# A change to a kernel

A Trainium2 kernel in raw Bass. Each change is traced through the code before it is run; then its result is given, and at the end why.

## The inputs

From the reference program:

~~~python
kernel_name = 'mk_cond_resid_d4_seqx_r4_e2dbf8'
~~~

The reference program's inputs, by name, type and shape:

~~~text
x: float32 [64, 64, 512]
itok_B_1_198: int32 [64]
itok_Bx257_0_4111: int32 [64, 257]
itok_B_37_3939: int32 [64]
itok_B_0_15: int32 [64]
itok_B_0_6: int32 [64]
L0_cond_weights: float32 [200, 64, 64]
L1_cond_Wq: float32 [512, 512]
L1_cond_Wk: float32 [256, 512]
L1_cond_Wv: float32 [256, 512]
L1_cond_Wo: float32 [512, 512]
L1_cond_q_norm_scale: float32 [64]
L1_cond_k_norm_scale: float32 [64]
L1_cond_k_blocks: float32 [4112, 4, 16, 64]
L1_cond_v_blocks: float32 [4112, 4, 16, 64]
L2_cond_W: float32 [16, 512, 512]
L2_cond_b: float32 [16, 512]
L3_cond_W: float32 [512, 512]
L3_cond_A: float32 [8, 16, 512]
L3_cond_Bm: float32 [8, 512, 16]
L3_cond_scalings: float32 [8]
~~~

## The kernel

This version passes the check below. Parts that the changes do not touch are left out, as marked.

~~~python
from contextlib import ExitStack
import concourse.bass as bass
from concourse import mybir
F32 = mybir.dt.float32
I32 = mybir.dt.int32
F32R = mybir.dt.float32r
ALU = mybir.AluOpType
ACT = mybir.ActivationFunctionType
AXX = mybir.AxisListType.X
NB, T, D = 64, 64, 512
PAIRS = NB // 2
P = 128
KC = D // P
H, G, HD = 8, 4, 64
GP = G // 2
BLOCK, NBLK, NPOOL = 16, 257, 4112
# ... lines 17 to 19 left out
SLOTS = 21
SPAN = SLOTS * BLOCK
CH = SPAN // 3
# ... lines 23 to 27 left out
MASKW = SPAN + A_MAX
BIG = float(1 << 17)
NEG = -1e30
KVW = 2 * G * HD
# ... lines 32 to 37 left out
class Pair:
    def __init__(self, i, par):
        self.i, self.par, self.n = i, par, i * 2 + par
    def move(self, by):
        return Pair(self.i + (self.par + by) // 2, (self.par + by) % 2)
def at(tile, per_tile, i):
    return tile * per_tile + (i + 1)
def wait(eng, sem, value):
    if isinstance(value, int) and value <= 0:
        return
    eng.wait_ge(sem, value)
def wait_all(eng, passed, *pairs):
    for sem, value in pairs:
        wait(eng, sem, value)
    eng.sem_inc(passed, 1)
def exact_products(mm, out, pairs, start, stop):
    todo = [(l, r) for lh, ll, rh, rl in pairs for l, r in ((lh, rh), (lh, rl), (ll, rh))]
    for i, (l, r) in enumerate(todo):
        last = mm(out, l, r, start=start and i == 0, stop=stop and i == len(todo) - 1)
    return last
def build(nc, t, out):
    ctx = ExitStack()
    with ctx:
# ... lines 61 to 64 left out
        bank = [ctx.enter_context(nc.psum_tensor(f"bank{i}", [P, 512], F32)) for i in range(8)]
# ... lines 66 to 137 left out
        with pa:
# ... lines 139 to 150 left out
            QK = sa("QK", [P, H + G, HD])
            SQ = sa("SQ", [P, H + G, HD])
            RT = sa("RT", [P, H + G, HD])
            SW = sa("SW", [P, H + G, HD])
            KVR = sa("KVR", [P, KVW])
            QR = sa("QR", [P, H, HD])
# ... lines 157 to 161 left out
            tab1 = sa("tab1", [P, 2, PAIRS, HD])
            tab2 = sa("tab2", [P, 2, PAIRS, HD])
            inv = sa("inv", [P, HD // 2])
            nsc = sa("nsc", [P, 2, HD])
            nscn = sa("nscn", [P, 2, HD])
# ... lines 167 to 169 left out
            trig = sa("trig", [P, 5, PAIRS, HD // 2])
# ... lines 171 to 208 left out
            has, oldi, newi = (flat[:, 3 * MR + i * SPAN:3 * MR + (i + 1) * SPAN] for i in range(3))
# ... lines 210 to 239 left out
            def _(dve):
# ... lines 241 to 251 left out
                step(v.tensor_scalar(pos[:, :], kvb[:, :], pmf[:, 0:1], None, ALU.add))
                step(v.tensor_tensor(ang[:, :, :], pos[:, :].unsqueeze(2).to_broadcast([P, PAIRS, HD // 2]),
                                     inv[:, :].unsqueeze(1).to_broadcast([P, PAIRS, HD // 2]), ALU.mult))
                both = (0, 0.0), (1, 0.25)
                def each(ins_of):
                    for k, turn in both:
                        n[0] += 1
                        ins_of(k, turn).then_inc(s_prep, 1)
                    dve.wait_ge(s_prep, n[0])
                each(lambda k, turn: v.tensor_scalar(trk[:, k], ang[:, :, :], 1.0 / (2 * PI), turn, ALU.mult, ALU.add))
                each(lambda k, turn: v.tensor_scalar(trk[:, k], trk[:, k], MAGIC, MAGIC, ALU.add, ALU.subtract))
                each(lambda k, turn: v.scalar_tensor_tensor(tr[:, k], trk[:, k], -C1, ang[:, :, :], ALU.mult, ALU.add))
                each(lambda k, turn: v.scalar_tensor_tensor(tr[:, k], trk[:, k], -C2, tr[:, k], ALU.mult, ALU.add))
                each(lambda k, turn: v.tensor_scalar(tr[:, k], tr[:, k], turn * 2 * PI, 3.1415925, ALU.add, ALU.min))
                each(lambda k, turn: v.tensor_scalar(tr[:, k], tr[:, k], -3.1415925, None, ALU.max))
                v.tensor_scalar(nsc[:, :, :], nsc[:, :, :], 1.0, None, ALU.add).then_inc(s_arg, 1)
                dve.wait_ge(s_arg, 1)
                step(v.tensor_scalar(nscn[:, :, :], nsc[:, :, :], -1.0, None, ALU.mult))
                def tables(a, b):
                    hh = HD // 2
                    for q in range(2):
# ... lines 273 to 275 left out
                        v.tensor_tensor(tab1[:, q, a:b, hh:HD], trk[:, 1, a:b], w(nsc, hh), ALU.mult)
                        v.tensor_tensor(tab2[:, q, a:b, 0:hh], trk[:, 0, a:b], w(nsc, 0), ALU.mult)
                        step(v.tensor_tensor(tab2[:, q, a:b, hh:HD], trk[:, 0, a:b], w(nscn, hh), ALU.mult))
                def indices():
                    dve.wait_ge(s_wq, KC)
                    for i_, f_, j_, g_ in ((kvi, kvf, ti, slot0), (kri, krf, kr2, kr3)):
                        step(v.tensor_copy(f_[:, :], i_[:, :]))
                        yield
                        step(v.tensor_scalar(j_[:, :], f_[:, :], float(1 - WINDOW), 0.0, ALU.add, ALU.max))
# ... lines 285 to 293 left out
                    step(v.scalar_tensor_tensor(rw[:, :], slotw[:, :], -float(BLOCK), kvf[:, :], ALU.mult, ALU.add))
# ... lines 295 to 297 left out
                    step(v.tensor_scalar(moff[:, :], krf[:, :], float(A_MAX), None, ALU.add))
# ... lines 299 to 303 left out
                    step(v.tensor_scalar(sl21[:, :], f257[:, 0:SLOTS], slot0[:, 0:1], None, ALU.add))
                    yield
                    step(v.tensor_scalar(sl5[:, :], f257[:, 0:WSLOTS], slotw[:, 0:1], None, ALU.add))
# ... lines 307 to 325 left out
                    step(v.scalar_tensor_tensor(c80[:, :, :].rearrange("p a b -> p (a b)"), u80[:, :], bcf[:, 0:1],
                                                v80[:, :], ALU.add, ALU.mult))
# ... lines 328 to 346 left out
                    step(v.scalar_tensor_tensor(phys[:, :, :], tab21[:, :].unsqueeze(2).to_broadcast([NB, SLOTS, BLOCK]),
                                                float(BLOCK), io, ALU.mult, ALU.add))
                    yield
                    dve.wait_ge(s_lw, 1)
                    lw = bank[6][0:NB, 0:SPAN]
                    step(v.tensor_scalar(has[:, :], lw, 0.0, BIG, ALU.is_gt, ALU.mult))
                    yield
                    step(v.tensor_tensor(oldi[:, :], has[:, :], phys[:, :, :].rearrange("p a b -> p (a b)"), ALU.add))
# ... lines 355 to 357 left out
                    step(v.scalar_tensor_tensor(newi[:, :], lw, -1.0, has[:, :], ALU.add, ALU.add), "idx")
# ... lines 359 to 376 left out
                def first(q):
                    dve.wait_ge(s_xin, at(q, 16, 15))
                    dve.wait_ge(s_l0, at(q, 1, 0))
                    wait(dve, s_x1o, 16 * q)
                    wait(dve, s_xtp, q)
                    v.tensor_tensor(X1[:, :], bank[0][:, :], X[:, :], ALU.add).then_inc(s_x1, 1)
# ... lines 383 to 388 left out
                def rotated(p, a, b, q, which):
                    dst, tab = ((RT, tab1), (SW, tab2))[which - 1]
                    v.tensor_tensor(dst[:, a:b, :], QK[:, a:b, :],
                                    tab[:, q, bass.ds(p, 1), :].to_broadcast([P, b - a, HD]),
                                    ALU.mult).then_inc(s_rope, 1)
                def body(p):
                    if has_pair(p):
                        dve.wait_ge(s_qe, at(p, 1, 0))
                        wait(dve, s_sum, p)
                        rotated(p, 0, H, 0, 2)
                        wait(dve, s_qr, p)
# ... lines 400 to 407 left out
                    v.tensor_reduce(ss[:, :], SQ[:, :, :], AXX, ALU.add).then_inc(s_rope, 1)
                    dve.wait_ge(s_rope, at(p, R, R - 1))
                    v.tensor_scalar(var[:, :], ss[:, :], 1.0 / HD, EPS, ALU.mult, ALU.add).then_inc(s_var, 1)
# ... lines 411 to 414 left out
                def split(high, low, raw):
                    return v.tensor_tensor(low, raw, high.bitcast(F32), ALU.subtract)
# ... lines 417 to 430 left out
                def late_low(i):
                    def run():
                        dve.wait_ge(s_wlh, i + 1)
                        part = slice(i * 1024, (i + 1) * 1024)
                        split(wlh[:, part], wll[:, part], wlr[:, part]).then_inc(s_wl, 1)
                        if i == 4:
                            dve.wait_ge(s_wlh, 6)
                            low = slice(32, 32 + E)
# ... lines 439 to 448 left out
            def _(sp):
# ... lines 450 to 465 left out
                def blocks(q):
                    numbers = [sp.value_load(cond[0:1, bass.ds(q * 2 + half, 1)], min_val=0, max_val=S0 - 1)
                               for half in range(2)]
                    wait(sp, s_l0, q)
                    for half, number in enumerate(numbers):
                        part = slice(half * T, (half + 1) * T)
# ... lines 472 to 531 left out
            def _(pool):
# ... lines 533 to 554 left out
                def body(p):
                    if not has_pair(p):
                        return
                    hh = HD // 2
                    g = nc.gpsimd
                    pool.wait_ge(s_rope, at(p, 5, 3))
                    g.tensor_tensor(RT[:, :, 0:hh], RT[:, :, 0:hh], SW[:, :, hh:HD], ALU.add).then_inc(s_rsum, 1)
                    pool.wait_ge(s_rsum, at(p, 1, 0))
                    g.tensor_tensor(RT[:, :, hh:HD], RT[:, :, hh:HD], SW[:, :, 0:hh], ALU.add).then_inc(s_sum, 1)
                    pool.wait_ge(s_sum, at(p, 1, 0))
                    pool.wait_ge(s_ri, at(p, 1, 0))
                    wait(pool, s_qtp, p)
                    wait(pool, s_kvo, 16 * p)
                    g.tensor_tensor(QR[:, :, :], RT[:, 0:H, :], ri[:, 0:H].unsqueeze(2).to_broadcast([P, H, HD]),
                                    ALU.mult)
                    g.tensor_tensor(KVR[:, 0:G * HD].rearrange("p (g d) -> p g d", g=G), RT[:, H:H + G, :],
                                    ri[:, H:H + G].unsqueeze(2).to_broadcast([P, G, HD]),
# ... lines 572 to 574 left out
            def _(act):
                def copy(dst, src):
                    return nc.scalar.activation(dst, src, ACT.Copy)
                def turned(q):
                    act.wait_ge(s_xtp, at(q, 1, 0))
                    wait(act, s_kvps, q)
# ... lines 581 to 587 left out
                def late_high(i):
                    def run():
                        act.wait_ge(s_wlate, 16 * 7)
                        part = slice(i * 1024, (i + 1) * 1024)
# ... lines 592 to 595 left out
                def body(p):
                    if has_pair(p):
                        act.wait_ge(s_qps, at(p, 1, 0))
                        wait(act, s_rope, 5 * p)
# ... lines 600 to 603 left out
                        bk = bank[3][:, 0:G * HD].rearrange("p (g d) -> p g d", g=G)
# ... lines 605 to 608 left out
                    if has_pair(p - 1):
                        wait(act, s_qto, 16 * (p - 1))
# ... lines 611 to 613 left out
                    if has_pair(p):
                        act.wait_ge(s_var, at(p, 1, 0))
                        nc.scalar.activation(sd[:, :], var[:, :], ACT.Sqrt).then_inc(s_sd, 1)
                        wait(act, s_kvo, 16 * p)
                        copy(KVR[:, G * HD:KVW], bank[3][:, G * HD:KVW]).then_inc(s_ve, 1)
                bodies(act, body, {p: late_high(i) for i, p in enumerate((26, 27, 28, 29, 30))})
            @block.tensor
            def _(pe):
                mm = nc.tensor.matmul
                def counts():
                    pe.wait_ge(s_prep, PREP["later"])
                    for i2 in range(WSLOTS):
                        for i in range(WSLOTS):
                            last = mm(bank[5][0:NB, i2 * BLOCK:(i2 + 1) * BLOCK],
# ... lines 628 to 630 left out
                def writers():
                    pe.wait_ge(s_prep, PREP["uc"])
                    for m in range(SLOTS):
                        for i in range(WSLOTS):
                            last = mm(bank[6][0:NB, m * BLOCK:(m + 1) * BLOCK],
# ... lines 636 to 646 left out
                def l0(q):
                    pe.wait_ge(s_xin, at(q, 16, 15))
                    pe.wait_ge(s_bd, at(q, 32, 31))
                    wait(pe, s_x1, q)
                    mm(bank[0][:, :], bd[:, :], X[:, :], start=True, stop=True).then_inc(s_l0, 1)
                def xt(q):
                    pe.wait_ge(s_x1, at(q, 1, 0))
                    wait(pe, s_xt, q)
# ... lines 655 to 658 left out
                def body(p):
                    if has_pair(p):
                        pe.wait_ge(s_xt, at(p, 1, 0))
                        wait(pe, s_qe, p)
                        exact_products(mm, bank[2][:, :], [(XTH[:, k, :], XTL[:, k, :], wqh[:, k, 0:512],
                                                            wql[:, k, 0:512]) for k in range(KC)],
                                       True, True).then_inc(s_qps, 1)
                        wait(pe, s_ve, p)
                        exact_products(mm, bank[3][:, :], [(XTH[:, k, :], XTL[:, k, :], wqh[:, k, 512:1024],
# ... lines 668 to 673 left out
                    if has_pair(p - 1):
                        pe.wait_ge(s_qr, at(p - 1, 1, 0))
                        wait(pe, s_qt, p - 1)
# ... lines 677 to 688 left out
        with pb:
# ... lines 690 to 693 left out
            FM = [sbt(f"FM{i}", [P, SPAN]) for i in range(4)]
            QB = [sbt(f"QB{i}", [P, 2, KC, T]) for i in range(2)]
            KT = [sbt(f"KT{i}", [P, GP, SPAN]) for i in range(2)]
            SM = [sbt(f"SM{i}", [P, SPAN]) for i in range(2)]
            PR = [sbt(f"PR{i}", [P, SPAN]) for i in range(2)]
            PT = [sbt(f"PT{i}", [CH, NCH, P]) for i in range(2)]
            ON = [sbt(f"ON{i}", [P, G, HD]) for i in range(2)]
# ... lines 701 to 711 left out
            XB3 = sbt("XB3", [P, D])
            XO = sbt("XO", [P, D])
# ... lines 714 to 728 left out
            s_ost = sem("out_stored")
            s_ktp = sem("keys_turned")
            s_kt = sem("kt_ready")
            s_s = sem("scores_done")
            s_mx = sem("max_ready")
# ... lines 734 to 752 left out
            s_x3 = sem("x3_ready")
# ... lines 754 to 760 left out
            s_l3 = sem("l3_done")
            s_xo = sem("out_ready")
# ... lines 763 to 775 left out
            def _(pool):
                def body(pr, attention, dense, adapted):
                    if not attention:
# ... lines 779 to 782 left out
                    def held(b):
                        k, n = 2 * pr.par + b, p * 2 + b
# ... lines 785 to 790 left out
                                out=KV[k][:, c, :], out_offset=None, in_=t["pool"],
                                in_offset=bass.IndirectOffsetOnAxis(ap=idxs[k][:, c:c + 1], axis=0),
                                bounds_check=NPOOL * BLOCK - 1, oob_is_err=False).then_inc(s_old[k], 16)
                    def fresh(b):
                        k, n = 2 * pr.par + b, p * 2 + b
                        m0 = pool.value_load(moff[0:1, bass.ds(n, 1)], min_val=0, max_val=A_MAX)
                        wait_all(pool, s_pass_pool, (s_mx, used(b)))
                        nc.gpsimd.tensor_copy(FM[k][:, :], mask[:, bass.ds(m0, SPAN)]).then_inc(s_reg[k], 1)
                        wait_all(pool, s_pass_pool, (s_old[k], at(pr.i, 16 * NCH, 16 * NCH - 1)))
                        for c in range(NCH):
                            pool.indirect_dma_start(
                                out=KV[k][:, c, :], out_offset=None, in_=kv_d,
                                in_offset=bass.IndirectOffsetOnAxis(ap=idxs[k][:, NCH + c:NCH + c + 1], axis=0),
                                bounds_check=NB * T - 1, oob_is_err=False).then_inc(s_new[k], 16)
                    if isinstance(p, int) and p == 0:
                        held(0)
                        held(1)
                        fresh(0)
                        fresh(1)
                    else:
                        for b in range(2):
                            held(b)
                            fresh(b)
                bodies(pool, body)
            @block.sync
            def _(sp):
                def queries(pr):
                    wait(sp, s_s, 8 * (pr.n - 1))
                    sp.dma_start(QB[pr.par][:, :, :, :].rearrange("p b c t -> p (b c t)"),
                                 qt_d[bass.ds(pr.n, 1)]).then_inc(s_qin[pr.par], 16)
                def store(q):
                    sp.wait_ge(s_xo, at(q, 1, 0))
                    sp.dma_start(out_v[bass.ds(q, 1)], XO[:, :]).then_inc(s_ost, 16)
                queries(Pair(0, 0))
                def body(pr, attention, dense, adapted):
                    p = pr.n
                    def weights(b):
                        e = sp.value_load(eid[0:1, bass.ds(p * 2 + b, 1)], min_val=0, max_val=E - 1)
                        wait(sp, s_w2l[b], KC * p)
                        sp.dma_start(W2[b][:, :], w2_v[bass.ds(e, 1)]).then_inc(s_w2in[b], 16)
                    if isinstance(p, int) and p == 0:
                        sp.wait_ge(s_new[1], 16 * NCH)
                    if attention:
                        weights(0)
                    if adapted:
                        store(p - 2)
                    if not attention:
                        return
                    wait(sp, s_x2, p)
                    sp.dma_start(XB1[:, :], x1_d[bass.ds(p, 1)]).then_inc(s_x1in, 16)
                    if not last_pair(pr):
                        queries(pr.move(1))
                    weights(1)
                bodies(sp, body)
                sp.wait_ge(s_ost, 16 * PAIRS)
            @block.scalar
            def _(act):
                def copy(dst, src):
                    return nc.scalar.activation(dst, src, ACT.Copy)
                def keys(pr, b, gp):
                    act.wait_ge(s_ktp, at(pr.n, 4, 2 * b + gp))
                    copy(KT[b][:, gp, :], bank[4][:, 0:SPAN]).then_inc(s_kt, 1)
                def exp(p, u):
                    act.wait_ge(s_m, at(p, 8, u))
                    wait(act, s_ptp, p * 8 + u - 1)
                    nc.scalar.activation(PR[u % 2][:, :], SM[u % 2][:, :], ACT.Exp, bias=nb[:, u:u + 1],
                                         scale=SCALE, accum_out=rs[:, u:u + 1]).then_inc(s_e, 1)
                def probs(p, u):
                    act.wait_ge(s_ptp, at(p, 8, u))
                    wait(act, s_pv, p * 8 + u - 1)
                    copy(PT[u % 2][:, :, :].rearrange("p c t -> p (c t)"),
                         bank[2 + u % 2][0:CH, 0:NCH * P]).then_inc(s_pt, 1)
                def heads(p, b):
                    act.wait_ge(s_otp, at(p, 2, b))
                    copy(OTH[:, :, b, :], bank[4][:, 0:256].rearrange("p (c t) -> p c t", c=KC)).then_inc(s_oth, 1)
                def high(q, b, k):
                    if k == 0:
                        act.wait_ge(s_w2in[b], at(q, 16, 15))
                        wait(act, s_l2, 2 * q - 1 + b)
                    part = slice(k * D, (k + 1) * D)
# ... lines 871 to 921 stand in the diff
                keys(Pair(0, 0), 0, 1)
                bodies(act, body)
            @block.vector
            def _(dve):
                v = nc.vector
                v.memset(OHS[:, :, :].bitcast(F32), 0.0).then_inc(s_ohz, 1)
                dve.wait_ge(s_ohz, 1)
                def low(dst, exact, high):
                    return v.tensor_tensor(dst, exact, high.bitcast(F32), ALU.subtract)
                def masked(pr, u):
                    p, k = pr.n, 2 * pr.par + u // 4
                    wait_all(dve, s_pass_dve, (s_reg[k], at(pr.i, 2, 1)), (s_e, p * 8 + u - 1), (s_s, at(p, 8, u)))
                    v.tensor_tensor_reduce(out=SM[u % 2][:, :], in0=bank[u % 2][:, 0:SPAN], in1=FM[k][:, :],
                                           scale=1.0, scalar=-3e38, op0=ALU.add, op1=ALU.max,
                                           accum_out=mx[:, u:u + 1]).then_inc(s_mx, 1)
                    dve.wait_ge(s_mx, at(p, 8, u))
                    v.tensor_scalar(nb[:, u:u + 1], mx[:, u:u + 1], -SCALE, None, ALU.mult).then_inc(s_m, 1)
                def norm(p, b):
                    dve.wait_ge(s_e, at(p, 8, 4 * b + 3))
                    v.reciprocal(rinv[:, 4 * b:4 * b + 4], rs[:, 4 * b:4 * b + 4]).then_inc(s_rinv, 1)
                    dve.wait_ge(s_pv, at(p, 8, 4 * b + 3))
                    dve.wait_ge(s_rinv, at(p, 2, b))
                    v.tensor_tensor(ON[b][:, :, :], bank[5][:, 0:256].rearrange("p (g d) -> p g d", g=G),
                                    rinv[:, 4 * b:4 * b + 4].unsqueeze(2).to_broadcast([P, G, HD]),
                                    ALU.mult).then_inc(s_on, 1)
                def heads(p, b):
                    dve.wait_ge(s_oth, at(p, 2, b))
                    low(OTL[:, :, b, :], bank[4][:, 0:256].rearrange("p (c t) -> p c t", c=KC),
                        OTH[:, :, b, :]).then_inc(s_ot, 1)
                def lowest(q, b, k):
                    dve.wait_ge(s_w2h[b], at(q, KC, k))
                    part = slice(k * D, (k + 1) * D)
                    low(W2L[b][:, part], W2[b][:, part], W2H[b][:, part]).then_inc(s_w2l[b], 1)
                def x3(q, b):
                    rows = slice(b * T, (b + 1) * T)
                    dve.wait_ge(s_l2, at(q, 2, b))
                    v.tensor_tensor(XB3[rows, :], L2BANK[b][0:T, :], XB2[rows, :], ALU.add).then_inc(s_x3a, 1)
                    dve.wait_ge(s_x3a, at(q, 2, b))
                    v.tensor_tensor(XB3[rows, :], L2BANK[b][T:P, :], XB3[rows, :], ALU.add).then_inc(s_x3, 1)
                def body(pr, attention, dense, adapted):
# ... lines 962 to 979 stand in the diff
                                        adapt[:, bass.ds(r * 2, 2)].unsqueeze(2).to_broadcast([P, 2, T]),
                                        ALU.mult).then_inc(s_xam, 1)
                        xam = XAM[:, :, :].rearrange("p b t -> p (b t)")
                        dve.wait_ge(s_xam, at(r, 1, 0))
                        v.tensor_copy(XAH[:, :], xam).then_inc(s_xah, 1)
                        dve.wait_ge(s_xah, at(r, 1, 0))
# ... lines 986 to 1030 stand in the diff
            @block.tensor
            def _(pe):
                mm = nc.tensor.matmul
                wo_h, wo_l, w3_h, w3_l = late(wlh, "wo"), late(wll, "wo"), late(wlh, "w3"), late(wll, "w3")
                a_h, a_l, b_h, b_l = late(wlh, "a"), late(wll, "a"), late(wlh, "b"), late(wll, "b")
                def turn_x(tile, s_done):
                    for k in range(KC):
                        last = nc.tensor.transpose(bank[7][:, k * P:(k + 1) * P], tile[:, k * P:(k + 1) * P],
                                                   ident[:, :])
                    last.then_inc(s_done, 1)
                def keys(pr, b, gp):
                    k = 2 * pr.par + b
                    if gp == 0:
                        pe.wait_ge(s_new[k], at(pr.i, 16 * NCH, 16 * NCH - 1))
                    for c in range(NCH):
# ... lines 1046 to 1063 stand in the diff
                    for c in range(NCH):
                        last = nc.tensor.transpose(bank[2 + u % 2][0:CH, c * P:(c + 1) * P],
                                                   PR[u % 2][:, c * CH:(c + 1) * CH], ident[:, :])
                    last.then_inc(s_ptp, 1)
                def values(pr, u):
                    p, b, g = pr.n, u // 4, u % 4
                    pe.wait_ge(s_pt, at(p, 8, u))
                    if g == 0:
                        wait(pe, s_on, 2 * p + b)
                    for c in range(NCH):
                        last = mm(bank[5][:, g * HD:(g + 1) * HD], PT[u % 2][:, c, :],
                                  KV[2 * pr.par + b][:, c, (G + g) * HD:(G + g + 1) * HD],
                                  start=(c == 0), stop=(c == NCH - 1))
                    last.then_inc(s_pv, 1)
                def heads(p, b):
                    pe.wait_ge(s_on, at(p, 2, b))
                    for gp in range(GP):
                        last = nc.tensor.transpose(bank[4][:, gp * P:(gp + 1) * P],
                                                   ON[b][:, 2 * gp:2 * gp + 2, :].rearrange("p g d -> p (g d)"),
                                                   ident[:, :])
                    last.then_inc(s_otp, 1)
                def output(q):
                    pe.wait_ge(s_ot, at(q, 2, 1))
                    wait(pe, s_xo, q)
                    tok = [x[:, :, :, :].rearrange("p c b t -> p c (b t)") for x in (OTH, OTL)]
                    exact_products(mm, bank[6][:, :], [(tok[0][:, c, :], tok[1][:, c, :], wo_h[:, c, :], wo_l[:, c, :])
                                                       for c in range(KC)], True, True).then_inc(s_o, 1)
                def bias(q, b):
                    mm(L2BANK[b][:, :], OHS[:, b, :], bparts[:, :], start=True, stop=False)
                def expert(q, b):
                    if b == 0:
                        pe.wait_ge(s_oh, at(q, 2, 1))
                        bias(q, 1)
                        pe.wait_ge(s_xt2, at(q, 1, 0))
                        bias(q, 0)
                    for k in range(KC):
                        pe.wait_ge(s_w2l[b], at(q, KC, k))
                        for i, w in enumerate((W2H[b], W2L[b])):
                            last = mm(L2BANK[b][:, :], XT2[:, k, b, :, :].rearrange("p h t -> p (h t)"),
                                      w[:, k * D:(k + 1) * D], start=False, stop=(k == KC - 1 and i == 1))
                    last.then_inc(s_l2, 1)
                x3t = [(XTH3[:, k, :], XTL3[:, k, :]) for k in range(KC)]
                def dense3(a, b, start):
                    exact_products(mm, bank[6][:, :], [(*x3t[k], w3_h[:, k, :], w3_l[:, k, :]) for k in range(a, b)],
                                   start, False)
                def body(pr, attention, dense, adapted):
                    p, q, r = pr.n, pr.n - 1, pr.n - 2
                    before, more = pr.move(-1), attention and not last_pair(pr)
# ... lines 1112 to 1126 stand in the diff
                        keys(pr, 1, 0)
                    if adapted:
                        pe.wait_ge(s_xt3, at(r, 1, 0))
                        exact_products(mm, bank[7][:, 0:P], [(a_h[:, k, :], a_l[:, k, :], *x3t[k]) for k in range(KC)],
# ... lines 1131 to 1139 stand in the diff
                    if adapted:
                        dense3(2, KC, False)
                        pe.wait_ge(s_xal, at(r, 1, 0))
# ... lines 1143 to 1185 stand in the diff
                keys(Pair(0, 0), 0, 0)
                pe.wait_ge(s_kt, 1)
                keys(Pair(0, 0), 0, 1)
                bodies(pe, body)
def kernel(**inputs):
    import numpy as np
    import concourse.bacc as bacc
    from concourse.bass_utils import run_bass_kernel_spmd
    a = {k: np.asarray(v) for k, v in inputs.items()}
    cond, tab, kv = a["itok_B_1_198"], a["itok_Bx257_0_4111"], a["itok_B_37_3939"]
    ident, adapter = a["itok_B_0_15"], a["itok_B_0_6"]
    order = [4 * gp + 2 * g2 + j for gp in range(GP) for j in range(2) for g2 in range(2)]
    wq = a["L1_cond_Wq"].reshape(H, HD, D)[order].reshape(H * HD, D)
    wo = a["L1_cond_Wo"].reshape(D, H, HD)[:, order].reshape(D, H * HD)
    def rows(pool):
        return pool.transpose(0, 2, 1, 3).reshape(NPOOL * BLOCK, G * HD)
    half = HD // 2
    arrays = {
        "x": a["x"].reshape(NB * T, D),
        "w0": a["L0_cond_weights"].reshape(S0 * T, T),
        "cond": cond,
        "kv2": kv.reshape(PAIRS, 2).T,
        "kv": kv,
        "tab": tab,
        "id": ident,
        "ad": adapter,
        "scal": np.repeat(a["L3_cond_scalings"], RANK).reshape(P, 1),
        "inv": (np.float32(1.0) / np.float32(10000.0) ** (np.arange(half, dtype=np.float32) / np.float32(half))),
        "qs": a["L1_cond_q_norm_scale"],
        "ks": a["L1_cond_k_norm_scale"],
        "wqkv": np.concatenate([wq, a["L1_cond_Wk"], a["L1_cond_Wv"]]).T,
        "woT": wo.T,
        "pool": np.concatenate([rows(a["L1_cond_k_blocks"]), rows(a["L1_cond_v_blocks"])], axis=1),
        "w2": a["L2_cond_W"].reshape(E, KC, P, D).transpose(0, 2, 1, 3).reshape(E * P, KC * D),
        "b2": a["L2_cond_b"],
        "w3T": a["L3_cond_W"].T,
        "aT": a["L3_cond_A"].reshape(NA * RANK, D).T,
        "bT": a["L3_cond_Bm"].transpose(0, 2, 1).reshape(NA * RANK, D),
    }
    arrays = {k: np.ascontiguousarray(v) for k, v in arrays.items()}
    nc = bacc.Bacc("TRN2", target_bir_lowering=False, num_devices=1)
    t = {k: nc.dram_tensor(f"in_{k}", v.shape, mybir.dt.from_np(v.dtype), kind="ExternalInput").ap()
         for k, v in arrays.items()}
    out = nc.dram_tensor("out_dram", (NB * T, D), F32, kind="ExternalOutput").ap()
    build(nc, t, out)
    r = run_bass_kernel_spmd(nc, [{f"in_{k}": v for k, v in arrays.items()}], core_ids=[0])
    return r.results[0]["out_dram"].reshape(NB, T, D)
~~~

## The check

Each version is built for the chip and then run in the instruction-level simulator with its race detector on. The run must end, and the outputs must be finite and agree with the reference within bounds. A version can fail by a data race, a semaphore race, a deadlock, NaN or inf, wrong values, a read of memory that it has not written, or a refusal by the build. The simulator fills memory that was never written with NaN and refuses most reads of bytes that still belong to an earlier tile.

## Change 1, to the kernel above

~~~diff
--- before.py
+++ after.py
@@ -871,51 +871,50 @@
                     copy(W2H[b][:, part], W2[b][:, part]).then_inc(s_w2h[b], 1)
                 def body(pr, attention, dense, adapted):
                     p, q, r = pr.n, pr.n - 1, pr.n - 2
-                    if attention:
-                        exp(p, 0)
-                    if dense:
+                    if dense:
+                        probs(q, 6)
                         probs(q, 7)
                     if adapted:
                         act.wait_ge(s_x3p, at(r, 1, 0))
                         copy(XTH3[:, :, :].rearrange("p k t -> p (k t)"), bank[7][:, :]).then_inc(s_xt3h, 1)
                     if attention:
+                        exp(p, 0)
                         exp(p, 1)
+                        keys(pr, 1, 0)
                         probs(p, 0)
-                        keys(pr, 1, 0)
+                        probs(p, 1)
+                    if dense:
+                        heads(q, 1)
+                    if attention:
                         exp(p, 2)
-                        probs(p, 1)
-                    if dense:
-                        heads(q, 1)
+                        exp(p, 3)
+                    if dense:
                         high(q, 1, 0)
-                    if attention:
-                        exp(p, 3)
+                        high(q, 1, 1)
+                    if attention:
+                        keys(pr, 1, 1)
                         probs(p, 2)
-                    if dense:
-                        high(q, 1, 1)
-                        high(q, 1, 2)
-                    if attention:
-                        keys(pr, 1, 1)
+                        probs(p, 3)
                         exp(p, 4)
-                        probs(p, 3)
                     if dense:
                         act.wait_ge(s_x2p, at(q, 1, 0))
                         copy(XT2[:, :, :, 0, :], bank[7][:, :].rearrange("p (k b t) -> p k b t", b=2, t=T)
                              ).then_inc(s_xt2h, 1)
                     if attention:
                         exp(p, 5)
+                    if dense:
+                        high(q, 1, 2)
+                        high(q, 1, 3)
+                    if attention:
                         probs(p, 4)
-                    if dense:
-                        high(q, 1, 3)
-                    if attention:
+                        probs(p, 5)
                         if not last_pair(pr):
                             keys(pr.move(1), 0, 0)
                         exp(p, 6)
-                        probs(p, 5)
+                        exp(p, 7)
                         heads(p, 0)
                         for k in range(KC):
                             high(p, 0, k)
-                        exp(p, 7)
-                        probs(p, 6)
                         if not last_pair(pr):
                             keys(pr.move(1), 0, 1)
                 keys(Pair(0, 0), 0, 0)
@@ -962,18 +961,18 @@
                     p, q, r = pr.n, pr.n - 1, pr.n - 2
                     if attention:
                         masked(pr, 0)
+                        masked(pr, 1)
                     if adapted:
                         dve.wait_ge(s_xt3h, at(r, 1, 0))
                         low(XTL3[:, :, :].rearrange("p k t -> p (k t)"), bank[7][:, :],
                             XTH3[:, :, :].rearrange("p k t -> p (k t)")).then_inc(s_xt3, 1)
-                    if attention:
-                        masked(pr, 1)
                     if dense:
                         norm(q, 1)
                         for k in range(KC):
                             lowest(q, 0, k)
                     if attention:
                         masked(pr, 2)
+                        masked(pr, 3)
                     if adapted:
                         dve.wait_ge(s_xa, at(r, 1, 0))
                         v.tensor_tensor(XAM[:, :, :], bank[7][:, 0:P].rearrange("p (b t) -> p b t", b=2),
@@ -986,45 +985,41 @@
                         low(XAL[:, :], xam, XAH[:, :]).then_inc(s_xal, 1)
                     if dense:
                         heads(q, 1)
-                    if adapted:
-                        dve.wait_ge(s_l3, at(r, 1, 0))
-                        dve.wait_ge(s_x3, at(r, 2, 1))
-                        wait(dve, s_ost, 16 * r)
-                        v.tensor_tensor(XO[:, :], bank[6][:, :], XB3[:, :], ALU.add).then_inc(s_xo, 1)
-                    if attention:
-                        masked(pr, 3)
-                    if dense:
                         lowest(q, 1, 0)
                         for rows, cols in ((slice(0, 32), slice(0, T)), (slice(32, 64), slice(T, P))):
                             wait_all(dve, s_pass_dve, (s_l2, 2 * q))
                             v.tensor_copy(OHS[rows, :, cols],
                                           onehot[rows, bass.ds(q * 2, 2)].unsqueeze(2).to_broadcast([32, 2, T])
                                           ).then_inc(s_oh, 1)
+                    if adapted:
+                        dve.wait_ge(s_l3, at(r, 1, 0))
+                        dve.wait_ge(s_x3, at(r, 2, 1))
+                        wait(dve, s_ost, 16 * r)
+                        v.tensor_tensor(XO[:, :], bank[6][:, :], XB3[:, :], ALU.add).then_inc(s_xo, 1)
+                    if attention:
+                        masked(pr, 4)
+                        masked(pr, 5)
+                    if dense:
                         lowest(q, 1, 1)
-                        lowest(q, 1, 2)
                         dve.wait_ge(s_o, at(q, 1, 0))
                         dve.wait_ge(s_x1in, at(q, 16, 15))
                         v.tensor_tensor(XB2[:, :], bank[6][:, :], XB1[:, :], ALU.add).then_inc(s_x2, 1)
                     if attention:
-                        masked(pr, 4)
+                        norm(p, 0)
                     if dense:
                         dve.wait_ge(s_xt2h, at(q, 1, 0))
                         low(XT2[:, :, :, 1, :], bank[7][:, :].rearrange("p (k b t) -> p k b t", b=2, t=T),
                             XT2[:, :, :, 0, :]).then_inc(s_xt2, 1)
                     if attention:
-                        masked(pr, 5)
-                    if attention:
-                        norm(p, 0)
-                    if dense:
+                        masked(pr, 6)
+                        masked(pr, 7)
+                    if dense:
+                        lowest(q, 1, 2)
                         lowest(q, 1, 3)
-                    if attention:
-                        masked(pr, 6)
-                    if dense:
                         dve.wait_ge(s_x2, at(q, 1, 0))
                         x3(q, 0)
                     if attention:
                         heads(p, 0)
-                        masked(pr, 7)
                     if dense:
                         x3(q, 1)
                 bodies(dve, body)
@@ -1046,18 +1041,17 @@
                         last = nc.tensor.transpose(bank[4][:, c * CH:(c + 1) * CH],
                                                    KV[k][:, c, gp * P:(gp + 1) * P], ident[0:CH, 0:CH])
                     last.then_inc(s_ktp, 1)
-                def scores(pr, u):
-                    p, b, g = pr.n, u // 4, u % 4
-                    gp, g2 = g // 2, g % 2
-                    rows = slice(g2 * HD, (g2 + 1) * HD)
-                    if u == 0:
+                def scores(pr, j):
+                    p, b, gp = pr.n, j // 2, j % 2
+                    if j == 0:
                         pe.wait_ge(s_qin[pr.par], at(pr.i, 16, 15))
-                    if g2 == 0:
-                        pe.wait_ge(s_kt, at(p, 4, 2 * b + gp))
-                    wait(pe, s_mx, p * 8 + u - 1)
-                    mm(bank[u % 2][:, 0:SPAN],
-                       QB[pr.par][rows, b, 2 * gp:2 * gp + 2, :].rearrange("p c t -> p (c t)"),
-                       KT[b][rows, gp, :], start=True, stop=True).then_inc(s_s, 1)
+                    pe.wait_ge(s_kt, at(p, 4, j))
+                    wait(pe, s_mx, p * 8 + 2 * j)
+                    for g2 in range(2):
+                        rows = slice(g2 * HD, (g2 + 1) * HD)
+                        mm(bank[g2][:, 0:SPAN],
+                           QB[pr.par][rows, b, 2 * gp:2 * gp + 2, :].rearrange("p c t -> p (c t)"),
+                           KT[b][rows, gp, :], start=True, stop=True).then_inc(s_s, 1)
                 def turn(p, u):
                     pe.wait_ge(s_e, at(p, 8, u))
                     wait(pe, s_pt, p * 8 + u - 1)
@@ -1112,15 +1106,13 @@
                     if attention:
                         scores(pr, 0)
                     if dense:
+                        turn(q, 6)
                         turn(q, 7)
-                        values(before, 6)
                     if adapted:
                         pe.wait_ge(s_x3, at(r, 2, 1))
                         turn_x(XB3, s_x3p)
-                    if attention:
-                        scores(pr, 1)
-                        turn(p, 0)
-                    if dense:
+                    if dense:
+                        values(before, 6)
                         values(before, 7)
                     if attention:
                         pe.wait_ge(s_kt, at(p, 4, 1))
@@ -1131,9 +1123,9 @@
                                        True, True).then_inc(s_xa, 1)
                         dense3(0, 2, True)
                     if attention:
-                        scores(pr, 2)
+                        scores(pr, 1)
+                        turn(p, 0)
                         turn(p, 1)
-                        values(pr, 0)
                     if dense:
                         pe.wait_ge(s_kt, at(p, 4, 2)) if attention else pe.wait_ge(s_ot, at(q, 2, 0))
                         heads(q, 1)
@@ -1143,43 +1135,39 @@
                         exact_products(mm, bank[6][:, :], [(XAH[:, :], XAL[:, :], b_h[:, 0, :], b_l[:, 0, :])],
                                        False, True).then_inc(s_l3, 1)
                     if attention:
-                        scores(pr, 3)
-                        turn(p, 2)
+                        values(pr, 0)
                         values(pr, 1)
+                        scores(pr, 2)
                     if dense:
                         output(q)
                     if attention:
                         pe.wait_ge(s_ot, at(q, 2, 1)) if dense else pe.wait_ge(s_kt, at(p, 4, 2))
                         keys(pr, 1, 1)
-                        scores(pr, 4)
+                        turn(p, 2)
                         turn(p, 3)
                         values(pr, 2)
+                        values(pr, 3)
                     if dense:
                         pe.wait_ge(s_x2, at(q, 1, 0))
                         if adapted:
                             pe.wait_ge(s_xam, at(r, 1, 0))
                         turn_x(XB2, s_x2p)
                     if attention:
-                        scores(pr, 5)
+                        scores(pr, 3)
                         turn(p, 4)
-                        values(pr, 3)
+                        turn(p, 5)
                     if more:
                         pe.wait_ge(s_kt, at(p, 4, 3))
                         keys(pr.move(1), 0, 0)
                     if dense:
                         expert(q, 0)
                     if attention:
-                        scores(pr, 6)
-                        turn(p, 5)
                         values(pr, 4)
+                        values(pr, 5)
                         pe.wait_ge(s_kt, at(p + 1, 4, 0)) if more else pe.wait_ge(s_kt, at(p, 4, 3))
                         heads(p, 0)
                     if dense:
                         expert(q, 1)
-                    if attention:
-                        scores(pr, 7)
-                        turn(p, 6)
-                        values(pr, 5)
                     if more:
                         pe.wait_ge(s_ot, at(p, 2, 0))
                         keys(pr.move(1), 0, 1)
~~~

### Trace

1. Hunks in order.
- ACT body: `probs(q, 6)` and `probs(q, 7)` open the body and `probs(p, 6)` leaves its end. exp, probs, keys, heads and high are paired. Touches PR, PT, KT, OTH, W2H, banks 2, 3, 4, 7.
- DVE body, two hunks: `masked` runs in pairs 01, 23, 45, 67. XO, OHS, `norm(p, 0)` and `lowest(q, 1, 1..3)` move. Touches SM, mx, nb, XO, OHS, banks 0, 1, 4, 5, 6, 7.
- `scores(pr, j)`: one call issues two matmuls, into banks 0 and 1, with one wait `s_mx >= 8p+2j`.
- PE body, three hunks: four `scores` calls instead of eight; `turn(q, 6)` joins `turn(q, 7)` in the next body; values come in pairs.

2. `scores`, counts. Old u = 2j+g2. The old form waited for `p * 8 + u - 1`, so u=2j needed 8p+2j-1 and u=2j+1 needed 8p+2j. The new wait takes the larger before both. For j=0, p=0 the value is 0 and `wait` skips it. For p=5, j=3 the value is 46, meaning masked(5,5) has read bank 1. Both banks are free, and `at(p, 4, j)` equals the old `at(p, 4, 2 * b + gp)`. Four calls give eight `s_s` increments per pair, so `s_s, at(p, 8, u)` still names unit u. The SP `queries` wait of 8(n-1) keeps its meaning.

3. Could the adjacent matmuls on rows 0–63 and 64–127 collide? They are different row tiles, and the Trainium skill's PSUM page forbids different row tiles in one bank at once. Here `bank[g2]` differs. The TensorE page says matmuls complete in program order, so the `s_s` counts arrive in order.

4. PR and bank 2/3 rotation. `exp(p,u)` needs `s_ptp >= 8p+u-1`, so turn u-2 has read PR[u%2]. `turn` needs `s_pt >= 8p+u-1`, so probs u-2 has emptied the bank. `probs` needs `s_pv >= 8p+u-1`, so values u-2 has read PT. The waits are by count and the calls still run in rising u, so no buffer loses its guard. What remains is whether some wait faces work placed later on its producer's queue.

5. Body 0, attention only. PE issues keys (0,0), waits kt 1, issues keys (0,1), then scores(0) gives s_s=2. DVE masked 0 and 1 give mx=2. ACT exp 0 and 1 follow, with `s_ptp` values -1 and 0 skipped.
- PE waits kt 2, turns keys (1,0), issues scores(1) (mx 2 met), then turns 0 and 1. ACT copies keys (1,0), then probs 0 and 1.
- DVE masked 2 and 3 need s_e 1 and 2: met. ACT exp 2 and 3 need s_ptp 1 and 2: met.
- PE values 0 and 1, scores(2) (kt 3, mx 4), keys (1,1), turns 2 and 3, then values 2 and 3 after ACT probs 2 and 3.
- DVE masked 4 and 5 need s_e 3 and 4: met. PE scores(3) needs kt 4 and mx 6. ACT exp 4 and 5 precede turns 4 and 5.
- DVE `norm(p, 0)` needs s_pv 4, met by values 3. It releases `values(pr, 4)`, which waits s_on 1. Masked 6 and 7 need s_e 5 and 6: met.
- ACT probs 4 and 5, next keys, exp 6 and 7 (s_ptp 5 and 6), heads, high. PE's kt 5 and s_ot 1 are met. Body 0 ends with units 6 and 7 exponentiated but not turned.

6. Middle body p=5, q=4, r=3, first half. PE: scores(0) needs mx 40, met by body 4. `turn(q, 6)` needs s_e 39 and s_pt 37; `turn(q, 7)` needs 40 and 38, that is probs(4,5), which ACT ran in body 4. ACT `probs(q, 6)` needs s_pv 37 and `probs(q, 7)` needs 38: values 4 and 5 of body 4. Values 6 and 7 then pass.
- turn_x(XB3) needs s_x3 8, met by the end of DVE body 4. ACT copies XTH3 before exp 0; x3p needs nothing from exp 0.
- DVE now runs masked 1 before XTL3. Is its score ready? Yes: scores(0) supplies both units before PE waits s_xt3. Masked 1 also needs s_e 40, met.
- `norm(q, 1)` needs s_pv 40: values 7 precede PE's `keys(pr, 1, 0)`. `s_xa` and scores(1) follow without a back edge.

7. Second part of body 5. PE `heads(q, 1)` waits kt 23 (ACT keys after exp 1) and s_on 10 (norm(4,1)). ACT `heads(q, 1)` sits before exp 2; its producer needs only turns 0 and 1, so exp 2 is not required.
- DVE masked 2 and 3 now precede XAM. They need scores(1) and exp 0 and 1, all earlier, so `s_xal` reaches PE and `s_l3` fires.
- New order: `lowest(q, 1, 0)` and OHS precede XO, while PE `output(q)` waits `s_xo`. `lowest` needs `high(q, 1, 0)`, behind ACT exp 2 and 3, which need masked 2 and 3: done. `high` needs s_l2 8, from body 4, and W2[1], loaded by SP's weights(1) in body 4, whose own wait `KC * 4` was met there. OHS also needs s_l2 8. No cycle.

8. Third part. PE keys (1,1) waits s_ot 10, so bank 4 is read by both ACT and DVE. Turns 2 and 3 need exp 2 and 3; values 2 and 3 need probs 2 and 3, which follow ACT's keys (1,1). DVE masked 4 and 5 use scores(2), which PE issued before `output(q)`, so `s_x2` is reachable.
- ACT `exp(p, 4)` precedes the XT2 copy and exp 5 follows it. PE's turn_x(XB2) precedes scores(3) and turn 5, and waits on neither.
- DVE `norm(p, 0)` needs s_pv 44: values 3 come before the s_x2 wait on PE, so it cannot block XT2's low part.

9. Last part. Expert(q,0) needs s_xt2, ahead of masked 6 on DVE. Values 4 need probs 4, behind ACT `high(q, 1, 2)` and `(1, 3)`, which have no wait of their own. Expert(q,1) needs `lowest(q, 1, 2..3)`, now after masked 6 and 7; these need scores(3) and exp 4 and 5, all earlier. ACT exp 6 and 7 need turns 4 and 5 and masked 6 and 7, met. `heads(p, 0)` on DVE follows `x3(q, 0)`, needing s_l2 9 from expert(q,0). PE's final s_ot 11 is met. The last ACT keys pass after `high(p, 0, k)`, whose s_l2 9 is met.

10. Tail. At p=32 ACT begins with probs(31,6..7) and PE with turns 6 and 7; heads(31,1) waits s_ot 63, given by heads(31,0). DVE skips every masked. At p=33 only the adapted work runs.

11. Shared memory under the moves. XO reads bank 6 before `output` through s_xo. The L2BANK definition is left out, but the full-bank writes after s_x2 and s_xt2 keep their order relative to turn_x(XB2), XB2 and x3. KT[b] is rewritten only after an `s_ktp` that PE issues behind the scores that read it. rs columns 0–3 are rewritten after masked(p+1,u), behind norm(p,0) on DVE. Pool's held waits are partly left out; pv and mx counts still advance in the same unit order, and values(q,7) precedes the next pair's keys.

12. Weighing. No guard was lost and no queue cycle was found. The riskiest new access is the second score write into bank 1, closed by `wait(pe, s_mx, p * 8 + 2 * j)`. The riskiest ordering is XO behind `lowest(q, 1, 0)`, closed by `high(q, 1, 0)` depending on no unit of pair p past 3. The forecast is a pass; the residue is the omitted Pool waits.

Verdict before the run: it passes the check (chance of passing: 90 in 100).

### Result

The version passed the check. It also gave the right result on a Trainium2 chip.

## Why change 1 passed

A near version failed with a data race:

~~~text
PsumBankConflict: PSUM bank conflict (core 0): PE WRITE(bank4) and the earlier Activation READ(bank4) both use PSUM bank 4, partitions 0-31, and nothing orders them: the earlier instruction is Activation instruction #269 and engine PE is only synchronized with Activation instructions through #268.
Prior Instruction I-3408 : ACT Activation wait:S[keys_turned]>=2 out=[dt.float32@KT0_set+336:[[672, 128], [1, 336]]] in=[dt.float32@bank4_set:[[512, 128], [1, 336]], 0, 1, 0] func=ActivationFunctionType.Copy  update:S[kt_ready]++1
[cut]
~~~

From that version to this one:

~~~diff
--- before.py
+++ after.py
@@ -1116,4 +1116,5 @@
                         values(before, 7)
                     if attention:
+                        pe.wait_ge(s_kt, at(p, 4, 1))
                         keys(pr, 1, 0)
                     if adapted:
~~~

The easiest place to break is bank 4 in the first attention body. `keys(Pair(0, 0), 0, 1)` fills it, ACT copies it into `KT[0]`, and PE then rewrites it in `keys(pr, 1, 0)`. The line that holds PE back is `pe.wait_ge(s_kt, at(p, 4, 1))`, which is `s_kt >= 2` for p=0.

The near version differs only by lacking that line. Its message names a PE write and an Activation read of bank 4, the reader waiting `S[keys_turned]>=2` and writing `KT0_set+336`: the second keys copy. PE was synchronized through #268, one Activation instruction short; #268 is likely the first keys copy, covered by `pe.wait_ge(s_kt, 1)`.

Before the change, `turn(p, 0)` stood ahead of these keys. Its wait on `exp(p, 0)`, queued after the copy on ACT, also covered the read. The change moves `turn(p, 0)` behind the keys. In later bodies `values(before, 6)` needs `probs(q, 6)`, queued after the copy, so cover remains; at p=0 the dense calls are absent and `scores(pr, 0)` asks only for `s_kt` 1.

The deciding rule, from the message and the PSUM page, is that two engines on one bank and quadrant need an order.

The trace in hindsight. The forecast was right. Step 5 decided it for the real hazard with "PE waits kt 2, turns keys (1,0)", but the trace never tied that wait to bank 4, and step 12 picked bank 1 as the riskiest new access. It missed that moving `turn(p, 0)` left the `s_kt` wait as sole cover at p=0.

Step 11 is false in "values(q,7) precedes the next pair's keys": `keys(pr.move(1), 0, 0)` and `keys(pr.move(1), 0, 1)` are issued in the body before `values(before, 7)`. Only that pair's b=1 keys come later. Step 1 is wrong that keys and heads are paired on ACT: the diff moves them but leaves each a single call.

The Pool remark in step 11 rested partly on left-out lines; the result settles that doubt and the absence of a queue cycle.

To carry over. When a reorder moves a PE instruction past a rewrite of a PSUM bank, check whether its wait was covering another engine's read of that bank, and test the first body, where the previous pair's waits are absent.
